# A change to a kernel

A Trainium2 kernel in raw Bass. Each change is traced through the code before it is run; then its result is given, and at the end why.

## The inputs

From the reference program:

~~~python
kernel_name = 'mk_xattn_seq_d4_seqx_r4_5b8101'
~~~

The reference program's inputs, by name, type and shape:

~~~text
x: float32 [32, 128, 256]
ctx_1024: float32 [32, 128, 256]
mask_SxS2_ik0: int32 [128, 128]
mask_Bx1x1xS2_if1: int32 [32, 1, 1, 128]
L0_xattn_Wq1: float32 [16, 256, 16]
L0_xattn_Wk1: float32 [16, 256, 16]
L0_xattn_Wv1: float32 [16, 256, 16]
L0_xattn_Wq2: float32 [16, 256, 16]
L0_xattn_Wk2: float32 [16, 256, 16]
L0_xattn_Wv2: float32 [16, 256, 16]
L0_xattn_ln1_g: float32 [256]
L0_xattn_ln1_b: float32 [256]
L0_xattn_ln2_g: float32 [256]
L0_xattn_ln2_b: float32 [256]
L0_xattn_ln3_g: float32 [256]
L0_xattn_ln3_b: float32 [256]
L0_xattn_fc1_w: float32 [256, 256]
L0_xattn_fc1_b: float32 [256]
L0_xattn_fc2_w: float32 [256, 256]
L0_xattn_fc2_b: float32 [256]
L1_xattn_self_wq: float32 [256, 256]
L1_xattn_self_bq: float32 [256]
L1_xattn_self_wk: float32 [256, 256]
L1_xattn_self_bk: float32 [256]
L1_xattn_self_wv: float32 [256, 256]
L1_xattn_self_bv: float32 [256]
L1_xattn_self_wo: float32 [256, 256]
L1_xattn_self_bo: float32 [256]
L1_xattn_cross_wq: float32 [256, 256]
L1_xattn_cross_bq: float32 [256]
L1_xattn_cross_wk: float32 [256, 256]
L1_xattn_cross_bk: float32 [256]
L1_xattn_cross_wv: float32 [256, 256]
L1_xattn_cross_bv: float32 [256]
L1_xattn_cross_wo: float32 [256, 256]
L1_xattn_cross_bo: float32 [256]
L1_xattn_ff_w1: float32 [256, 1024]
L1_xattn_ff_b1: float32 [1024]
L1_xattn_ff_w2: float32 [1024, 256]
L1_xattn_ff_b2: float32 [256]
L1_xattn_n1_g: float32 [256]
L1_xattn_n1_b: float32 [256]
L1_xattn_n2_g: float32 [256]
L1_xattn_n2_b: float32 [256]
L1_xattn_n3_g: float32 [256]
L1_xattn_n3_b: float32 [256]
L2_xattn_Wq: float32 [256, 1024]
L2_xattn_bq: float32 [1024]
L2_xattn_Wk: float32 [256, 1024]
L2_xattn_bk: float32 [1024]
L2_xattn_Wv: float32 [256, 1024]
L2_xattn_bv: float32 [1024]
L2_xattn_Wo: float32 [1024, 256]
L2_xattn_bo: float32 [256]
L2_xattn_gamma: float32 [256]
L2_xattn_beta: float32 [256]
L3_xattn_W_qkv: float32 [768, 256]
L3_xattn_b_qkv: float32 [768]
L3_xattn_W_o: float32 [256, 256]
L3_xattn_b_o: float32 [256]
L3_xattn_ln_gamma: float32 [256]
L3_xattn_ln_beta: float32 [256]
~~~

## The kernel

This version passes the check below. Parts that the changes do not touch are left out, as marked.

~~~python
from contextlib import ExitStack
import numpy as np
import concourse.bass as bass
from concourse import mybir
ALU = mybir.AluOpType
ACT = mybir.ActivationFunctionType
AX_X = mybir.AxisListType.X
F32 = mybir.dt.float32
F32R = mybir.dt.float32r
BF16 = mybir.dt.bfloat16
I32 = mybir.dt.int32
P = 128
BATCH, SEQ, D, HEADS = 32, 128, 256, 16
KC = D // P
DK, DK2 = 16, 64
FF0, FF1 = 256, 1024
LANES = 8
# ... lines 18 to 22 left out
BIG = 2.0 ** 100
EPS = 1e-5
WIDE = 4
MASKED_BY_LENGTH = (0, 1)
# ... lines 27 to 33 left out
COLUMN_BIASES = [("f0", FF0), ("q2", D), ("k2", D), ("q3", D), ("k3", D), ("f1", FF1),
# ... lines 35 to 41 left out
    at, out = 0, {}
# ... lines 43 to 46 left out
W_AT, W_COLS = {}, 0
# ... lines 48 to 50 left out
CB_AT, CB_COLS = offsets(COLUMN_BIASES, lambda n: n // P)
ROW_AT, ROW_COLS = offsets(ROWS)
CONSTS = [("ident", P), ("causal", P), ("khead", 4), ("qhead", HU), ("iota", P)]
C_AT, C_COLS = offsets(CONSTS)
LN_OF = {("att", 0): "ln0", ("att", 1): "ln1", ("ff", 1): "lnf", ("att", 2): "ln2", ("att", 3): "ln3",
# ... lines 56 to 60 left out
def att(n):
    return n // LANES % ATTS
def batch(n):
    return n // (LANES * ATTS) * LANES + n % LANES
def slot(b, a):
# ... lines 66 to 79 stand in the diff
        orders[engine].append((round(at * 1000), item))
    def tile(at, reader, *item):
        put("PE", at, *item)
        put(reader, at + AFTER_PE, *item)
# ... lines 84 to 90 stand in the diff
        tile(n + o["XT"], "ACT", "XT", XT_FOR_ATT[a], b)
        if XT_FOR_ATT[a] in ADDED_AFTER_XT:
            put("POOL", n + o["XT"] + 0.15, "add", XT_FOR_ATT[a], b)
        if a == WIDE:
            for h in range(2):
                u = 2 * n + h
                tile(n + o["Q"][h], "ACT", "Q", n, h)
                tile(n + o["K"][h], "DVE", "K", n, h)
                tile(n + o["V"][h], "DVE", "V", n, h)
# ... lines 100 to 105 left out
                    tile(n + o["TP"][h] + 0.01 * r, "ACT", "TP", u, r)
                tile(n + o["PV"][h], "ACT", "PVW", u)
            tile(n + o["E3"], "DVE", "E3", n)
# ... lines 109 to 125 stand in the diff
        for h in range(2):
            u = 2 * n + h
            steps.setdefault(n + S_STEP[h], {})["S"] = u
# ... lines 129 to 133 left out
        tile(n + o["MT"], "DVE", "MT", n)
        tile(n + o["PV"], "ACT", "PV", n)
        tile(n + o["E1"], "DVE", "E1", n)
        if a in NO_OUT_WEIGHT:
            put("POOL", n + o["residual"], "residual", n)
            norm(n + o["LN"], "att", n)
        else:
            tile(n + o["E2"], "ACT", "E2", n)
# ... lines 142 to 148 stand in the diff
            put("POOL", n + o["XF"] + 0.15, "add", j, b)
            for c in range(1 if a == 1 else 2):
                tile(n + o["F1"] + 0.02 * c, "ACT", "F1", n, c)
            tile(n + o["F2"][a], "DVE", "F2", n)
# ... lines 153 to 167 stand in the diff
    out = []
    for it in ORDER["PE"]:
        if it[0] == "ST" and it[step_part] is not None:
# ... lines 171 to 176 left out
    for it in ORDER["PE"]:
# ... lines 178 to 184 left out
INDEX = {
    "tile": pick("PE", ON_TILES),
    "tile_act": pick("ACT", ON_TILES),
    "tile_dve": pick("DVE", ON_TILES),
# ... lines 189 to 199 left out
    "e2": [it[1] for it in pick("PE", {"E2"})],
    "context": [it for it in pick("ACT", {"PV", "PVW"})],
    "residual": [it[1] for it in pick("POOL", {"residual"})],
# ... lines 203 to 208 stand in the diff
    "batch": list(range(BATCH)),
    "wide": [it[1] for it in pick("DVE", {"sums"})],
# ... lines 211 to 217 stand in the diff
    for it in INDEX["tile"]:
        if it[0] in ("Q", "K", "V"):
# ... lines 220 to 226 left out
def place_probabilities(count):
# ... lines 228 to 230 left out
    for it in ORDER["ACT"]:
        if it[0] == "exp":
            n = it[1] // 2
            key, until = ("exp", it[1]), ("TP", it[1], 1) if wide(n) else ("PV", n)
# ... lines 235 to 243 left out
def build(nc, x, ctx_in, mask_ss, mask_bs, weights, col_bias, row_vec, consts, out):
    with ExitStack() as stack:
        def sb(name, shape, dt=F32):
            return stack.enter_context(nc.sbuf_tensor(name, shape, dt))
        def ring(count, name, shape, dt=F32):
            return [sb(f"{name}{i}", shape, dt) for i in range(count)]
        def sem(name):
            return stack.enter_context(nc.semaphore(name))
        W = sb("W", [P, W_COLS])
        RV = sb("RV", [P, ROW_COLS])
        CB = sb("CB", [P, CB_COLS])
        ident, ident_b = sb("ident", [P, P]), sb("ident_b", [P, P], BF16)
        causal_b, mask_ss_b = sb("causal_b", [P, P], BF16), sb("mask_ss_b", [P, P], BF16)
        ones_b, iota = sb("ones_b", [P, P], BF16), sb("iota", [P, P])
        half = sb("half", [P, 1])
        spare, own, q_rows = sb("spare", [P, 2]), sb("own", [P, 2]), sb("q_rows", [P, 4, 2])
        spare_row, at_row = sb("spare_row", [P, 1]), sb("at_row", [P, 4])
        q_scale, q_bias, k_ones = sb("q_scale", [P, 2]), sb("q_bias", [P, 4, 2, 2]), sb("k_ones", [P, 2, 2])
        key_bias = sb("key_bias", [P, BATCH])
        X, CT = ring(LANES, "X", [P, D]), ring(LANES, "CT", [P, D])
        seen0, seen1 = ring(LANES, "seen0_", [P, 1]), ring(LANES, "seen1_", [P, 1])
        c_in, CmT = ring(2, "c_in", [P, D]), ring(2, "CmT", [P, D])
        XT = ring(4, "XT", [P, D])
        Qx, Kx, K = ring(3, "Qx", [P, 2, D]), ring(3, "Kx", [P, 2, D]), ring(2, "K", [P, D])
# ... lines 268 to 274 stand in the diff
        q0 = ring(2, "q0_", [P, 2, P])
# ... lines 276 to 286 stand in the diff
        w_in = {name: sem(f"w_{name}") for name, _ in WEIGHTS}
        rows_in, rows_late_in, cols_in, consts_in, masks_in = (sem("rows_in"), sem("rows_late_in"), sem("cols_in"),
                                                               sem("consts_in"), sem("masks_in"))
        x_loaded, stored = [sem(f"x_loaded{i}") for i in range(LANES)], [sem(f"stored{i}") for i in range(LANES)]
        c_loaded, m_loaded = [sem(f"c_loaded{i}") for i in range(2)], [sem(f"m_loaded{i}") for i in range(2)]
        ready_act, ready_dve = sem("ready_act"), sem("ready_dve")
        setup = sem("setup")
        tile_full, tile_act, tile_dve = sem("tile_full"), sem("tile_act"), sem("tile_dve")
        s_scores, t_scores = sem("s_scores"), sem("t_scores")
        maxima = sem("maxima")
# ... lines 297 to 311 stand in the diff
            n = dict(WEIGHTS)[name]
            return W[:, W_AT[name] + k * n + a:W_AT[name] + k * n + b]
        def row(name, n=D):
            return RV[:, ROW_AT[name]:ROW_AT[name] + n]
        def bias(name, c):
            return CB[:, CB_AT[name] + c:CB_AT[name] + c + 1]
        def done(kind, key):
            return AT[kind][key] + 1
        def waiter(eng):
            passed = {}
            def once(s, value):
                if passed.get(s, 0) < value:
                    eng.wait_ge(s, value)
                    passed[s] = value
            return once
        def tile_of(it):
            return M[AT["tile"][it] % TILES]
        def on_ring(buffers, kind, key):
            return buffers[AT[kind][key] % len(buffers)]
        def lane(b):
            return b % LANES
        def heads(mask):
            return mask.unsqueeze(1).to_broadcast([mask.shape[0], 4, P])
        def chunks(ap):
            return ap.rearrange("p (c t) -> p c t", t=P)
        block = stack.enter_context(nc.Block())
        @block.sync
        def _(sp):
# ... lines 340 to 361 left out
            sp.dma_start(RV[:, early:ROW_COLS],
                         row_vec[0:1, early:ROW_COLS].to_broadcast([P, ROW_COLS - early])).then_inc(rows_late_in, 16)
# ... lines 364 to 366 left out
            for kind, b in ORDER["SP"]:
                if kind == "x":
# ... lines 369 to 375 stand in the diff
                        sp.wait_ge(mask_done, done("batch", b - 2))
# ... lines 377 to 383 stand in the diff
        @block.tensor
        def _(pe):
            once = waiter(pe)
            def evicted(it):
                if it in AT["tile_act"]:
                    once(tile_act, done("tile_act", it))
                else:
                    once(tile_dve, done("tile_dve", it))
# ... lines 392 to 395 left out
            def free_scores(part, u):
                before = BANK_BEFORE[(part, u)]
# ... lines 398 to 407 left out
            def turn(dst, src, n):
                for i in range(n):
                    last = pe.transpose(dst[:, i * P:(i + 1) * P], src[:, i * P:(i + 1) * P], ident[:, :])
                return last
# ... lines 412 to 419 left out
            def by_tokens(it, name, parts, n, at=0):
                once(w_in[name], 16)
                product(tile_of(it)[:, 0:n], parts,
                        [weight(name, k, at, at + n) for k in range(len(parts))]).then_inc(tile_full, 1)
            def split(src, count):
                return [src[:, k * P:(k + 1) * P] for k in range(count)]
# ... lines 426 to 469 left out
            for it in ORDER["PE"]:
# ... lines 471 to 473 left out
                if kind == "XT":
                    _, j, b = it
                    if j == 0:
# ... lines 477 to 494 stand in the diff
                    if a in (0, 2):
# ... lines 496 to 502 stand in the diff
                        src = CT[lane(b)]
                    if kind == "K":
# ... lines 505 to 571 left out
                    turn(tile_of(it), on_ring(nmax, "narrow", n), 1).then_inc(tile_full, 1)
# ... lines 573 to 608 left out
                    turn(tile_of(it), on_ring(OT, "context", ("PV", n)), 4).then_inc(tile_full, 1)
# ... lines 610 to 639 left out
        def _(act):
# ... lines 641 to 645 left out
            at = C_AT["causal"]
            act.activation(causal_b[:, :], Pr[0][:, at:at + P], ACT.Copy).then_inc(ready_act, 1)
            act.wait_ge(cols_in, 16)
            for it in ORDER["ACT"]:
# ... lines 650 to 652 left out
                if kind == "XT":
                    _, j, b = it
                    i = AT["xt"][(j, b)]
                    if i >= len(XT):
                        act.wait_ge(tile_full, done("tile", XT_LAST[INDEX["xt"][i - len(XT)]]))
                    act.activation(XT[i % len(XT)][:, :], tile_of(it)[:, 0:D], ACT.Copy).then_inc(tile_act, 1)
                elif kind == "CT":
                    b = it[1]
# ... lines 661 to 666 stand in the diff
                    i = AT["narrow"][n]
                    if i >= len(K):
                        before = INDEX["narrow"][i - len(K)]
                        act.wait_ge(keys_done, done("keys", before))
                        if att(before) in MASKED_BY_LENGTH:
                            act.wait_ge(tile_full, done("tile", ("L", before)))
# ... lines 673 to 679 left out
                elif kind == "Q":
# ... lines 681 to 683 left out
                    if a == WIDE:
                        i = AT["s_unit"][2 * n + h]
                        before = [u for u in INDEX["s_unit"][max(0, i - 3):i] if wide(u // 2)]
                        if before:
                            act.wait_ge(s_scores, done("s_unit", before[-1]))
# ... lines 689 to 691 left out
                        last.then_inc(tile_act, 1)
                        continue
                    i, q = AT["narrow"][n], on_ring(Qx, "narrow", n)
# ... lines 695 to 700 stand in the diff
                                                  ACT.Identity, bias=q_bias[:, which, c, half_of:half_of + 1],
                                                  scale=q_scale[:, half_of:half_of + 1])
                    last.then_inc(tile_act, 1)
# ... lines 704 to 710 left out
                elif kind == "exp":
# ... lines 712 to 715 left out
                    if wide(u // 2):
                        act.wait_ge(maxima, done("max", u))
                        nm = on_ring(nmax_w, "wide", u)
                        for i in range(HU):
                            last = act.activation(p[:, i * P:(i + 1) * P], SC[u % 2][:, i * P:(i + 1) * P], ACT.Exp,
                                                  bias=nm[:, i:i + 1])
# ... lines 722 to 729 left out
                elif kind == "TP":
                    _, u, r = it
                    p, freed_by = Pr[P_HOME[("turned", u)]], P_FREED_BY[("turned", u)]
                    if freed_by is not None:
                        act.wait_ge(tile_full, done("tile", freed_by))
                    act.activation(p[:, r * 512:(r + 1) * 512], tile_of(it)[:, :], ACT.Copy).then_inc(tile_act, 1)
                elif kind in ("PV", "PVW"):
                    i, o = AT["context"][it], on_ring(OT, "context", it)
# ... lines 738 to 750 stand in the diff
                    if i >= len(OnT):
                        act.wait_ge(tile_full, done("tile", ("E3", INDEX["e2"][i - len(OnT)])))
                    act.activation(on_ring(OnT, "e2", n)[:, :], tile_of(it)[:, 0:D], ACT.Copy).then_inc(tile_act, 1)
# ... lines 754 to 759 stand in the diff
                        last = act.activation(H[:, (4 * c + j) * P:(4 * c + j + 1) * P],
                                              tile_of(it)[:, j * P:(j + 1) * P], ACT.Relu if a == 1 else ACT.Gelu,
                                              bias=bias("f0" if a == 1 else "f1", 4 * c + j))
                    last.then_inc(tile_act, 1)
        @block.vector
        def _(dve):
            once = waiter(dve)
# ... lines 767 to 777 left out
            dve.tensor_copy(iota[:, :], table("iota", P))
# ... lines 779 to 800 left out
            for which, a in enumerate((2, 3, 5)):
                at = CB_AT[f"q{a}"]
                dve.tensor_tensor(q_bias[:, 1 + which, :, :], CB[:, at:at + 2].unsqueeze(2).to_broadcast([P, 2, 2]),
                                  q_scale[:, :].unsqueeze(1).to_broadcast([P, 2, 2]), ALU.mult)
            at = CB_AT["q4"]
# ... lines 806 to 809 left out
            for i in range(2):
                dve.memset(nmax[i][:, :], 0.0)
                dve.memset(q0[i][:, :, :], 0.0)
                dve.memset(mask_i[i][:, :], 0)
# ... lines 814 to 840 stand in the diff
                    dve.wait_ge(m_loaded[b % 2], 16 * (b // 2 + 1))
                    if b >= 3:
                        dve.wait_ge(t_scores, done("t_unit", 2 * slot(b - 3, 3) + 1))
                    dve.tensor_scalar(mask_row[b % 3][:, :], mask_i[b % 2][:, :], 0.0, -BIG, ALU.is_equal,
                                      ALU.mult).then_inc(mask_done, 1)
                elif kind == "K":
                    _, n, h = it
                    i = AT["s_unit"][2 * n + h]
                    before = [u for u in INDEX["s_unit"][max(0, i - 3):i] if wide(u // 2)]
                    if before:
                        dve.wait_ge(s_scores, done("s_unit", before[-1]))
                    at = CB_AT["k4"] + 4 * h
# ... lines 853 to 866 stand in the diff
                    for half_of in range(2):
                        last = dve.scalar_tensor_tensor(
# ... lines 869 to 871 left out
                    last.then_inc(tile_dve, 1)
                elif kind == "V":
                    _, n, h = it
                    if att(n) == WIDE:
                        i = AT["wide"][2 * n + h]
                        if i >= 2:
                            dve.wait_ge(tile_full, done("tile", ("PVW", INDEX["wide"][i - 2])))
                        dve.tensor_copy(V64[h][:, :], tile_of(it)[:, :]).then_inc(tile_dve, 1)
# ... lines 880 to 903 stand in the diff
                    k = on_ring(Kx, "narrow", n)
                    for half_of in range(2):
# ... lines 906 to 934 left out
                    dve.tensor_reduce(on_ring(wsum, "wide", u)[:, :],
                                      Pr[P_HOME[("exp", u)]][:, :].rearrange("p (h t) -> p h t", t=P), AX_X,
                                      ALU.add).then_inc(wide_sum, 1)
# ... lines 938 to 941 left out
                elif kind == "E1":
# ... lines 943 to 948 left out
                    if i >= len(O):
                        before = INDEX["e1"][i - len(O)]
# ... lines 951 to 961 left out
                    else:
                        last = dve.tensor_tensor(o, t[:, :, 0:DK], r, ALU.mult)
                    last.then_inc(tile_dve, 1)
# ... lines 965 to 979 stand in the diff
                                                        scalar=seen0[lane(b)][:, 0:1], in1=X[lane(b)][:, :],
                                                        op0=ALU.mult, op1=ALU.add)
                    else:
                        last = dve.tensor_tensor(y[:, :], tile_of(it)[:, 0:D], X[lane(b)][:, :], ALU.add)
                    last.then_inc(tile_dve, 1)
                elif kind == "LN":
                    _, what, n = it
                    key, a = (what, n), att(n)
                    if what == "att" and a in NO_OUT_WEIGHT:
                        dve.wait_ge(summed, done("residual", n))
                    else:
                        dve.wait_ge(tile_dve, done("tile_dve", ("E3" if what == "att" else "F2", n)))
# ... lines 992 to 1009 stand in the diff
                                             in1=row(LN_OF[(what, att(n))] + "b"), op0=ALU.mult,
                                             op1=ALU.add).then_inc(normed, 1)
        @block.gpsimd
        def _(pool):
            once = waiter(pool)
            once(ready_act, 1)
            once(ready_dve, 1)
            zero = pool.to_reg(0.0)
            for it in ORDER["POOL"]:
# ... lines 1019 to 1033 stand in the diff
                    pool.wait_ge(tile_act, done("tile_act", ("K", n, 0)))
                    i, k, kx = AT["narrow"][n], on_ring(K, "narrow", n), on_ring(Kx, "narrow", n)
                    if i >= len(Kx):
                        pool.wait_ge(t_scores, done("t_unit", 2 * INDEX["narrow"][i - len(Kx)] + 1))
# ... lines 1038 to 1043 left out
                elif kind == "mask":
                    u = it[1]
                    pool.wait_ge(probs, done("exp", u))
# ... lines 1047 to 1067 stand in the diff
                    key = it[1:]
# ... lines 1069 to 1078 stand in the diff
                        pool.wait_ge(g0_half, done("add_g0", b))
                    pool.wait_ge(tile_full, done("tile", ("XT", j, b)))
                    pool.tensor_tensor(X_b[:, :], X_b[:, :], g0_seen[:, :] if name == "g0" else row(name),
                                       ALU.add).then_inc(added, 1)
# ... lines 1083 to 1086 left out
                    pool.tensor_tensor(p, p, on_ring(wrec, "wide", u)[:, :].unsqueeze(2).to_broadcast([P, HU, P]),
                                       ALU.mult).then_inc(wide_norm, 1)
# ... lines 1089 to 1142 left out
~~~

## The check

Each version is built for the chip and then run in the instruction-level simulator with its race detector on. The run must end, and the outputs must be finite and agree with the reference within bounds. A version can fail by a data race, a semaphore race, a deadlock, NaN or inf, wrong values, a read of memory that it has not written, or a refusal by the build. The simulator fills memory that was never written with NaN and refuses most reads of bytes that still belong to an earlier tile.

## Change 1, to the kernel above

~~~diff
--- before.py
+++ after.py
@@ -66,14 +66,17 @@
     return b // LANES * LANES * ATTS + a * LANES + b % LANES
 def wide(n):
     return att(n) == WIDE
-NARROW = dict(XT=-1.20, SM=-1.25, K=-0.92, Q=-0.86, L=-0.42, V=0.30, CT=0.40, MT=0.86, PV=2.66, E1=3.20, E2=3.54,
-              E3=3.74, XF=4.40, F1=4.62, F2={1: 4.90, 3: 5.10},
-              seen0=-1.15, keys=-0.88, q0=-0.78, mask_row=-0.30, residual=3.30, LN=3.40, SF=0.14)
+NARROW = dict(XT=-1.14, CM=-1.10, CT=-1.92, K=-0.94, Q=-0.88, L=-0.64, V=0.28, MT=0.93, PV=2.62, E1=3.20, E2=3.54,
+              E3=3.72, XF=4.24, F1=4.40, F2={1: 4.66, 3: 4.95}, seen0=-1.0, context=-1.75, keys=-0.80, q0=-0.86,
+              mask_row=-0.30, residual=3.32, LN=3.84)
 BROAD = dict(XT=-0.595, Q=(-0.23, 0.18), K=(-0.14, 0.32), S=(0.0, 0.59), V=(0.05, 0.64), TP=(0.73, 1.14),
              PV=(0.95, 1.27), E3=1.42, sums=(0.16, 0.76), scale=(0.25, 0.85))
+V_BIAS_AT = {2: 9.32, 3: 10.32, 4: 11.32, 5: 12.32}
 S_STEP, T_STEP = (0.0, 0.5), (1.5, 2.0)
-AFTER_PE, AFTER_SCORES = 0.03, 0.12
-LN_END = 0.25
+AFTER_PE, AFTER_SCORES = 0.03, 0.19
+LN_END = 0.22
+def by_pool(norm):
+    return norm[0] == "ff" and att(norm[1]) == 1
 def make_orders():
     orders = {"PE": [], "ACT": [], "DVE": [], "POOL": [], "SP": []}
     def put(engine, at, *item):
@@ -84,7 +87,11 @@
     def norm(at, what, n):
         put("DVE", at, "LN", what, n)
         put("POOL", at + 0.01, "rstd", what, n)
-        put("DVE", at + LN_END, "LN end", what, n)
+        if by_pool((what, n)):
+            put("ACT", at + 0.12, "normalise", what, n)
+            put("POOL", at + 0.18, "affine", what, n)
+        else:
+            put("DVE", at + LN_END, "LN end", what, n)
     steps = {}
     for n in range(SLOTS):
         a, b, o = att(n), batch(n), (BROAD if wide(n) else NARROW)
@@ -109,17 +116,18 @@
             norm(n + o["E3"] + 0.06, "att", n)
             continue
         if a == 0:
-            put("DVE", n + o["seen0"], "seen0", b)
+            put("DVE", n + o["seen0"], "largest0", b)
+            put("POOL", n + o["seen0"] + 0.08, "seen0", b)
+        if a == 1:
             tile(n + o["CT"], "ACT", "CT", b)
-        if a == 1:
-            put("POOL", n + o["SM"] - 0.20, "token mask", n)
-            tile(n + o["SM"], "DVE", "SM", n)
+            put("POOL", n + o["context"], "context", b)
+            tile(n + o["CM"], "ACT", "CM", b)
         if a == 3:
             put("DVE", n + o["mask_row"], "mask row", n)
         tile(n + o["K"], "ACT", "K", n, 0)
         put("POOL", n + o["keys"], "keys", n)
         tile(n + o["Q"], "ACT", "Q", n, 0)
-        tile(n + o["V"], "ACT" if a in (0, 1) else "DVE", "V", n, 0)
+        tile(n + o["V"], "ACT" if a in (0, 1, 2) else "DVE", "V", n, 0)
         if a in MASKED_BY_LENGTH:
             put("POOL", n + o["q0"], "q0", n)
             tile(n + o["L"], "DVE", "L", n)
@@ -142,7 +150,8 @@
             tile(n + o["E3"], "DVE", "E3", n)
             norm(n + o["E3"] + 0.06, "att", n)
         if a == 0:
-            put("DVE", n + o["LN"] + LN_END + 0.01, "seen1", b)
+            put("DVE", n + o["LN"] + LN_END + 0.02, "largest1", b)
+            put("POOL", n + o["LN"] + LN_END + 0.08, "seen1", b)
         if a in XT_FOR_FF:
             j = XT_FOR_FF[a]
             tile(n + o["XF"], "ACT", "XT", j, b)
@@ -153,15 +162,21 @@
             norm(n + o["F2"][a] + 0.05, "ff", n)
     for at, parts in steps.items():
         put("PE", at, "ST", parts.get("S"), parts.get("T"))
+    for a, at in V_BIAS_AT.items():
+        if a == WIDE:
+            put("DVE", at, "v bias wide", a)
+        else:
+            tile(at, "DVE", "VT", a)
+        tile(at + 0.40, "DVE", "VB", a)
     for b in range(BATCH):
         if b >= LANES:
             put("SP", slot(b - LANES, 5) + 4.2, "x", b)
-        put("SP", slot(b, 0) - 1.5 if b >= 2 else -9, "c", b)
+        put("SP", slot(b, 1) - 3 if b >= 2 else -9, "c", b)
         put("SP", slot(b, 3) - 3, "mask", b)
         put("SP", slot(b, 5) + 3.8, "store", b)
     return {engine: [it for _, it in sorted(items, key=lambda e: e[0])] for engine, items in orders.items()}
 ORDER = make_orders()
-ON_TILES = {"XT", "CT", "SM", "K", "Q", "V", "L", "MT", "PV", "PVW", "E1", "E2", "E3", "F1", "F2", "TP"}
+ON_TILES = {"VT", "VB", "XT", "CT", "CM", "K", "Q", "V", "L", "MT", "PV", "PVW", "E1", "E2", "E3", "F1", "F2", "TP"}
 def pick(engine, kinds):
     return [it for it in ORDER[engine] if it[0] in kinds]
 def scored(step_part):
@@ -203,6 +218,7 @@
     "norm": [it[1:] for it in pick("DVE", {"LN"})],
     "rstd": [it[1:] for it in pick("POOL", {"rstd"})],
     "norm_end": [it[1:] for it in pick("DVE", {"LN end"})],
+    "affine": [it[1:] for it in pick("POOL", {"affine"})],
     "add": [it[1:] for it in pick("POOL", {"add"})],
     "add_g0": [it[2] for it in pick("POOL", {"add"}) if it[1] == 2],
     "ff": [it[1] for it in pick("PE", {"F2"})],
@@ -211,7 +227,8 @@
 }
 AT = {k: {key: i for i, key in enumerate(v)} for k, v in INDEX.items()}
 BANK_BEFORE = score_bank_users()
-assert INDEX["norm"] == INDEX["rstd"] == INDEX["norm_end"] and INDEX["length"] == INDEX["q0"]
+assert INDEX["norm"] == INDEX["rstd"] and INDEX["norm_end"] == [key for key in INDEX["norm"] if not by_pool(key)]
+assert INDEX["affine"] == [it[1:] for it in pick("ACT", {"normalise"})] and INDEX["length"] == INDEX["q0"]
 assert INDEX["narrow"] == INDEX["keys"] == INDEX["e1"]
 def last_on_pe():
     last = {}
@@ -268,7 +285,7 @@
         V16 = ring(3, "V16_", [P, HEADS, 32])
         Pr = ring(4, "Pr", [P, 8 * P])
         OT = ring(3, "OT", [P, 4 * P])
-        O, OnT, Y, xc = ring(1, "O", [P, D]), ring(1, "OnT", [P, D]), ring(1, "Y", [P, D]), ring(2, "xc", [P, D])
+        O, OnT, Y, xc = ring(1, "O", [P, D]), ring(1, "OnT", [P, D]), ring(2, "Y", [P, D]), ring(2, "xc", [P, D])
         H = sb("H", [P, FF1])
         Qw, Kw, V64 = sb("Qw", [P, 4 * P]), sb("Kw", [P, 4 * P]), ring(2, "V64_", [P, 4 * P])
         nmax, nmax_w = ring(2, "nmax", [P, P]), ring(2, "nmax_w", [P, HU])
@@ -276,11 +293,12 @@
         ne, cnt, crec, lval = sb("ne", [P, P]), sb("cnt", [P, 1]), sb("crec", [P, 1]), sb("lval", [P, 1])
         len_row = sb("len_row", [P, P])
         mask_i, mask_row = ring(2, "mask_i", [P, P], I32), ring(3, "mask_row", [P, P], BF16)
-        seen_diag = ring(2, "seen_diag", [P, P], BF16)
+        q_col = ring(2, "q_col", [P, KC])
         rec = ring(2, "rec", [P, HEADS])
         wsum, wrec = ring(2, "wsum", [P, HU]), ring(2, "wrec", [P, HU])
-        stats, mv, rstd = sb("stats", [P, 6]), sb("mv", [P, 2]), ring(2, "rstd", [P, 1])
-        absmax, g0_seen = ring(2, "absmax", [P, 1]), sb("g0_seen", [P, D])
+        stats, mv, rstd = sb("stats", [P, 6]), ring(2, "mv", [P, 2]), ring(2, "rstd", [P, 1])
+        shift, xn = ring(2, "shift", [P, 1]), [H[:, D:2 * D], H[:, 2 * D:3 * D]]
+        absmax, g0_seen = ring(4, "absmax", [P, 1]), sb("g0_seen", [P, D])
         index = sb("index", [P, 16])
         SC = [stack.enter_context(nc.psum_tensor(f"SC{i}", [P, 1024], F32)) for i in range(2)]
         M = [stack.enter_context(nc.psum_tensor(f"M{i}", [P, 512], F32)) for i in range(TILES)]
@@ -297,15 +315,19 @@
         probs, masked = sem("probs"), sem("masked")
         keys_done, all_masks_in, masks_turned, bias_done = (sem("keys_done"), sem("all_masks_in"), sem("masks_turned"),
                                                             sem("bias_done"))
+        q_first, normalised, affine_half, normed_pool, mean_done = (sem("q_first"), sem("normalised"), sem("affine_half"),
+                                                                    sem("normed_pool"), sem("mean_done"))
         q0_done, len_ne, len_cnt, len_rec, len_val, len_row_done, len_done = (
             sem("q0_done"), sem("len_ne"), sem("len_cnt"), sem("len_rec"), sem("len_val"), sem("len_row_done"),
             sem("len_done"))
+        v_bias_wide = sem("v_bias_wide")
         recip_done, summed = sem("recip_done"), sem("summed")
         stats_done, var_done, eps_done, rstd_done, centred, normed = (
             sem("stats_done"), sem("var_done"), sem("eps_done"), sem("rstd_done"), sem("centred"), sem("normed"))
         g0_half, added = sem("g0_half"), sem("added")
-        abs0, seen0_done, abs1, seen1_done, diag_done = (sem("abs0"), sem("seen0_done"), sem("abs1"),
-                                                         sem("seen1_done"), sem("diag_done"))
+        cm_done = sem("cm_done")
+        abs0, seen0_done, abs1, seen1_done = (sem("abs0"), sem("seen0_done"), sem("abs1"),
+                                                         sem("seen1_done"))
         mask_done = sem("mask_done")
         wide_sum, wide_rec, wide_norm = sem("wide_sum"), sem("wide_rec"), sem("wide_norm")
         def weight(name, k, a, b):
@@ -369,7 +391,7 @@
                     sp.wait_ge(stored[lane(b)], 16 * (b // LANES))
                     load_x(b)
                 elif kind == "c" and b >= 2:
-                    sp.wait_ge(tile_full, done("tile", ("CT", b - 2)))
+                    sp.wait_ge(tile_full, done("tile", ("CM", b - 2)))
                     sp.dma_start(c_in[b % 2][:, :], ctx_in[b, :, :]).then_inc(c_loaded[b % 2], 16)
                 elif kind == "mask":
                     if b >= 2:
@@ -377,7 +399,7 @@
                     sp.dma_start(mask_i[b % 2][0:P:32, :],
                                  mask_bs[b:b + 1, :].to_broadcast([4, P])).then_inc(m_loaded[b % 2], 16)
                 elif kind == "store":
-                    sp.wait_ge(normed, done("norm", ("att", slot(b, 5))))
+                    sp.wait_ge(normed, done("norm_end", ("att", slot(b, 5))))
                     sp.dma_start(out[b, :, :], X[lane(b)][:, :]).then_inc(stored[lane(b)], 16)
             for b in range(BATCH - LANES, BATCH):
                 sp.wait_ge(stored[lane(b)], 16 * ROUNDS)
@@ -477,18 +499,30 @@
                         pe.wait_ge(x_loaded[lane(b)], 16 * (b // LANES + 1))
                     else:
                         what, a = XT_AFTER[j]
-                        pe.wait_ge(normed, done("norm", (what, slot(b, a))))
+                        if by_pool((what, slot(b, a))):
+                            pe.wait_ge(normed_pool, done("affine", (what, slot(b, a))))
+                        else:
+                            pe.wait_ge(normed, done("norm_end", (what, slot(b, a))))
                     turn(tile_of(it), X[lane(b)], KC).then_inc(tile_full, 1)
                 elif kind == "CT":
                     b = it[1]
                     pe.wait_ge(c_loaded[b % 2], 16 * (b // 2 + 1))
                     turn(tile_of(it), c_in[b % 2], KC).then_inc(tile_full, 1)
-                elif kind == "SM":
-                    n = it[1]
-                    once(ready_dve, 1)
-                    pe.wait_ge(diag_done, done("batch", batch(n)))
-                    pe.matmul(tile_of(it)[:, 0:P], ones_b[:, :], seen_diag[batch(n) % 2][:, :], start=True,
-                              stop=True).then_inc(tile_full, 1)
+                elif kind == "CM":
+                    b = it[1]
+                    pe.wait_ge(cm_done, done("batch", b))
+                    turn(tile_of(it), c_in[b % 2], KC).then_inc(tile_full, 1)
+                elif kind == "VT":
+                    once(rows_late_in, 16)
+                    turn(tile_of(it), row(f"v{it[1]}"), KC).then_inc(tile_full, 1)
+                elif kind == "VB":
+                    a = it[1]
+                    if a == WIDE:
+                        pe.wait_ge(v_bias_wide, 1)
+                        by_tokens(it, "o4", split(Qw, 4) + split(Kw, 4), D)
+                    else:
+                        evicted(("VT", a))
+                        by_tokens(it, f"o{a}", split(Qw, KC), D)
                 elif kind in ("K", "V"):
                     _, n, c = it
                     a, b = att(n), batch(n)
@@ -496,7 +530,7 @@
                         evicted(("XT", XT_FOR_ATT[a], b))
                         src = on_ring(XT, "xt", (XT_FOR_ATT[a], b))
                     elif a == 1:
-                        evicted(("SM", n))
+                        evicted(("CM", b))
                         src = CmT[b % 2]
                     else:
                         evicted(("CT", b))
@@ -661,6 +695,20 @@
                     if b >= LANES:
                         act.wait_ge(tile_full, done("tile", ("V", slot(b - LANES, 5), 0)))
                     act.activation(CT[lane(b)][:, :], tile_of(it)[:, 0:D], ACT.Copy).then_inc(tile_act, 1)
+                elif kind == "CM":
+                    b = it[1]
+                    if b >= len(CmT):
+                        act.wait_ge(tile_full, done("tile", ("V", slot(b - len(CmT), 1), 0)))
+                    act.activation(CmT[b % 2][:, :], tile_of(it)[:, 0:D], ACT.Copy).then_inc(tile_act, 1)
+                elif kind == "normalise":
+                    key = it[1:]
+                    i = AT["affine"][key]
+                    act.wait_ge(mean_done, i + 1)
+                    if i >= 2:
+                        act.wait_ge(normed_pool, i - 1)
+                    j = AT["norm"][key] % 2
+                    act.activation(xn[i % 2], on_ring(Y, "norm", key)[:, :], ACT.Identity, bias=shift[i % 2][:, 0:1],
+                                   scale=rstd[j][:, 0:1]).then_inc(normalised, 1)
                 elif kind == "K":
                     n = it[1]
                     a, k = att(n), on_ring(K, "narrow", n)
@@ -695,6 +743,12 @@
                     if i >= len(Qx):
                         act.wait_ge(t_scores, done("t_unit", 2 * INDEX["narrow"][i - len(Qx)] + 1))
                     which = {0: 0, 1: 0, 2: 1, 3: 2, 5: 3}[a]
+                    if a in MASKED_BY_LENGTH:
+                        i = AT["q0"][n]
+                        if i >= 2:
+                            act.wait_ge(q0_done, i - 1)
+                        act.activation(q_col[i % 2][:, :], chunks(tile_of(it)[:, 0:D])[:, :, 0], ACT.Copy,
+                                       scale=DK ** -0.5).then_inc(q_first, 1)
                     for half_of in range(2):
                         for c in range(KC):
                             last = act.activation(q[:, half_of, c * P:(c + 1) * P], tile_of(it)[:, c * P:(c + 1) * P],
@@ -738,13 +792,7 @@
                     if i >= len(OT):
                         before = INDEX["context"][i - len(OT)]
                         act.wait_ge(tile_full, done("tile", ("E1", before[1]) if before[0] == "PV" else ("E3", before[1] // 2)))
-                    if kind == "PV":
-                        last = act.activation(o[:, :], tile_of(it)[:, :], ACT.Copy)
-                    else:
-                        for t in range(4):
-                            last = act.activation(o[:, t * P:(t + 1) * P], tile_of(it)[:, t * P:(t + 1) * P],
-                                                  ACT.Identity, bias=bias("v4", 4 * (it[1] % 2) + t))
-                    last.then_inc(tile_act, 1)
+                    act.activation(o[:, :], tile_of(it)[:, :], ACT.Copy).then_inc(tile_act, 1)
                 elif kind == "E2":
                     n = it[1]
                     i = AT["e2"][n]
@@ -754,6 +802,8 @@
                 elif kind == "F1":
                     _, n, c = it
                     a, i = att(n), AT["ff"][n]
+                    if a == 3:
+                        once(normed_pool, LANES * (batch(n) // LANES + 1))
                     if i:
                         act.wait_ge(tile_full, done("tile", ("F2", INDEX["ff"][i - 1])))
                     for j in range(2 if a == 1 else 4):
@@ -814,27 +864,46 @@
             dve.wait_ge(masks_in, 16)
             dve.tensor_scalar(mask_ss_b[:, :], Pr[1][:, 0:P].bitcast(I32), 0.0, -BIG, ALU.is_equal, ALU.mult)
             dve.wait_ge(masks_turned, 1)
+            dve.tensor_scalar(iota[:, :], iota[:, :], -1.0 / BIG, None, ALU.mult)
             dve.tensor_copy(key_bias[:, :], M[TILES - 1][:, 0:BATCH]).then_inc(ready_dve, 1)
+            def free_sum(key):
+                i = AT["norm"][key]
+                if i >= len(Y):
+                    before = INDEX["norm"][i - len(Y)]
+                    if by_pool(before):
+                        once(normalised, done("affine", before))
+                    else:
+                        once(centred, done("norm_end", before))
             for it in ORDER["DVE"]:
                 kind = it[0]
                 if kind in ON_TILES:
                     dve.wait_ge(tile_full, done("tile", it))
-                if kind == "seen0":
+                if kind == "largest0":
                     b = it[1]
                     dve.wait_ge(x_loaded[lane(b)], 16 * (b // LANES + 1))
-                    dve.tensor_reduce(absmax[0][:, :], X[lane(b)][:, :], AX_X, ALU.max,
+                    if b >= 2:
+                        once(seen0_done, b - 1)
+                    dve.tensor_reduce(absmax[b % 2][:, :], X[lane(b)][:, :], AX_X, ALU.max,
                                       apply_absolute_value=True).then_inc(abs0, 1)
-                    dve.wait_ge(abs0, done("batch", b))
-                    dve.tensor_scalar(seen0[lane(b)][:, :], absmax[0][:, :], 0.0, None,
-                                      ALU.is_gt).then_inc(seen0_done, 1)
-                elif kind == "seen1":
+                elif kind == "largest1":
                     b = it[1]
-                    dve.wait_ge(normed, done("norm", ("att", slot(b, 0))))
-                    dve.tensor_reduce(absmax[1][:, :], X[lane(b)][:, :], AX_X, ALU.max,
+                    dve.wait_ge(normed, done("norm_end", ("att", slot(b, 0))))
+                    if b >= 2:
+                        once(seen1_done, b - 1)
+                    dve.tensor_reduce(absmax[2 + b % 2][:, :], X[lane(b)][:, :], AX_X, ALU.max,
                                       apply_absolute_value=True).then_inc(abs1, 1)
-                    dve.wait_ge(abs1, done("batch", b))
-                    dve.tensor_scalar(seen1[lane(b)][:, :], absmax[1][:, :], 0.0, None,
-                                      ALU.is_gt).then_inc(seen1_done, 1)
+                elif kind == "VT":
+                    dve.tensor_copy(Qw[:, 0:D], tile_of(it)[:, 0:D]).then_inc(tile_dve, 1)
+                elif kind == "v bias wide":
+                    at = CB_AT["v4"]
+                    dve.wait_ge(tile_full, done("tile", ("VB", 3)))
+                    dve.tensor_copy(chunks(Qw[:, :]), CB[:, at:at + 4].unsqueeze(2).to_broadcast([P, 4, P]))
+                    dve.tensor_copy(chunks(Kw[:, :]),
+                                    CB[:, at + 4:at + 8].unsqueeze(2).to_broadcast([P, 4, P])).then_inc(v_bias_wide, 1)
+                elif kind == "VB":
+                    r = row(f"o{it[1]}")
+                    dve.wait_ge(rows_late_in, 16)
+                    dve.tensor_tensor(r, tile_of(it)[:, 0:D], r, ALU.add).then_inc(tile_dve, 1)
                 elif kind == "mask row":
                     n = it[1]
                     b = batch(n)
@@ -853,14 +922,6 @@
                     dve.tensor_tensor(chunks(Kw[:, :]), chunks(tile_of(it)[:, :]),
                                       CB[:, at:at + 4].unsqueeze(2).to_broadcast([P, 4, P]),
                                       ALU.add).then_inc(tile_dve, 1)
-                elif kind == "SM":
-                    b = batch(it[1])
-                    dve.wait_ge(tile_act, done("tile_act", ("CT", b)))
-                    if b >= len(CmT):
-                        dve.wait_ge(tile_full, done("tile", ("V", slot(b - len(CmT), 1), 0)))
-                    dve.tensor_tensor(chunks(CmT[b % 2][:, :]), chunks(CT[lane(b)][:, :]),
-                                      tile_of(it)[:, 0:P].unsqueeze(1).to_broadcast([P, KC, P]),
-                                      ALU.mult).then_inc(tile_dve, 1)
                 elif kind == "MT":
                     n = it[1]
                     q = on_ring(Qx, "narrow", n)
@@ -880,24 +941,18 @@
                         continue
                     i = AT["narrow"][n]
                     dve.wait_ge(tile_full, done("tile", ("PV", INDEX["narrow"][i - 3])))
-                    once(rows_late_in, 16)
-                    dve.tensor_tensor(on_ring(V16, "narrow", n)[:, :, 0:DK],
-                                      tile_of(it)[:, 0:D].rearrange("p (h d) -> p h d", d=DK),
-                                      row(f"v{att(n)}").rearrange("p (h d) -> p h d", d=DK),
-                                      ALU.add).then_inc(tile_dve, 1)
+                    dve.tensor_copy(on_ring(V16, "narrow", n)[:, :, 0:DK],
+                                    tile_of(it)[:, 0:D].rearrange("p (h d) -> p h d", d=DK)).then_inc(tile_dve, 1)
                 elif kind == "L":
                     n = it[1]
-                    dve.tensor_scalar(ne[:, :], tile_of(it)[:, 0:P], spare_row[:, 0:1], None,
-                                      ALU.not_equal).then_inc(tile_dve, 1)
+                    dve.tensor_scalar(ne[:, :], tile_of(it)[:, 0:P], spare_row[:, 0:1], -1.0 / BIG, ALU.not_equal,
+                                      ALU.mult).then_inc(tile_dve, 1)
                     dve.wait_ge(tile_dve, done("tile_dve", it))
                     dve.tensor_reduce(cnt[:, :], ne[:, :], AX_X, ALU.add).then_inc(len_cnt, 1)
                     dve.wait_ge(len_cnt, done("length", n))
-                    dve.reciprocal(crec[:, :], cnt[:, :]).then_inc(len_rec, 1)
-                    dve.wait_ge(len_rec, done("length", n))
-                    dve.scalar_tensor_tensor(out=lval[:, :], in0=crec[:, :], scalar=-BIG, in1=cnt[:, :], op0=ALU.mult,
-                                             op1=ALU.mult).then_inc(len_val, 1)
+                    dve.reciprocal(lval[:, :], cnt[:, :]).then_inc(len_val, 1)
                     dve.wait_ge(len_val, done("length", n))
-                    dve.tensor_scalar(len_row[:, :], iota[:, :], cnt[:, 0:1], lval[:, 0:1], ALU.is_ge,
+                    dve.tensor_scalar(len_row[:, :], iota[:, :], cnt[:, 0:1], lval[:, 0:1], ALU.is_le,
                                       ALU.mult).then_inc(len_row_done, 1)
                     dve.wait_ge(len_row_done, done("length", n))
                     dve.wait_ge(keys_done, done("keys", n))
@@ -965,15 +1020,14 @@
                 elif kind == "E3":
                     n = it[1]
                     dve.wait_ge(added, done("add", (XT_FOR_ATT[att(n)], batch(n))))
-                    if AT["norm"][("att", n)]:
-                        once(centred, AT["norm"][("att", n)])
+                    free_sum(("att", n))
                     dve.tensor_tensor(on_ring(Y, "norm", ("att", n))[:, :], tile_of(it)[:, 0:D],
                                       X[lane(batch(n))][:, :], ALU.add).then_inc(tile_dve, 1)
                 elif kind == "F2":
                     n = it[1]
                     a, b = att(n), batch(n)
                     dve.wait_ge(added, done("add", (XT_FOR_FF[a], b)))
-                    once(centred, AT["norm"][("ff", n)])
+                    free_sum(("ff", n))
                     y = on_ring(Y, "norm", ("ff", n))
                     if a == 1:
                         last = dve.scalar_tensor_tensor(out=y[:, :], in0=tile_of(it)[:, 0:D],
@@ -992,18 +1046,27 @@
                     y, name = on_ring(Y, "norm", key), LN_OF[(what, a)]
                     dve.bn_stats(stats[:, :], y[:, :]).then_inc(stats_done, 1)
                     dve.wait_ge(stats_done, done("norm", key))
-                    dve.bn_aggr(mv[:, :], stats[:, :]).then_inc(var_done, 1)
+                    i = AT["norm"][key]
+                    m = mv[i % 2]
+                    if i >= 2:
+                        once(rstd_done, i - 1)
+                        if by_pool(INDEX["norm"][i - 2]):
+                            before = INDEX["norm"][i - 2]
+                            once(normalised, done("affine", before))
+                    dve.bn_aggr(m[:, :], stats[:, :]).then_inc(var_done, 1)
                     dve.wait_ge(var_done, done("norm", key))
-                    dve.tensor_scalar(on_ring(rstd, "norm", key)[:, :], mv[:, 1:2], EPS, None,
+                    dve.tensor_scalar(on_ring(rstd, "norm", key)[:, :], m[:, 1:2], EPS, None,
                                       ALU.add).then_inc(eps_done, 1)
+                    if by_pool(key):
+                        continue
                     once(rows_in if ROW_AT[name + "g"] < ROW_AT["v2"] else rows_late_in, 16)
-                    dve.scalar_tensor_tensor(out=on_ring(xc, "norm", key)[:, :], in0=y[:, :], scalar=mv[:, 0:1],
+                    dve.scalar_tensor_tensor(out=on_ring(xc, "norm", key)[:, :], in0=y[:, :], scalar=m[:, 0:1],
                                              in1=row(name + "g"), op0=ALU.subtract,
                                              op1=ALU.mult).then_inc(centred, 1)
                 elif kind == "LN end":
                     _, what, n = it
                     key, b = (what, n), batch(n)
-                    dve.wait_ge(centred, done("norm", key))
+                    dve.wait_ge(centred, done("norm_end", key))
                     dve.wait_ge(rstd_done, done("norm", key))
                     dve.scalar_tensor_tensor(out=X[lane(b)][:, :], in0=on_ring(xc, "norm", key)[:, :],
                                              scalar=on_ring(rstd, "norm", key)[:, 0:1],
@@ -1019,15 +1082,14 @@
                 kind = it[0]
                 if kind == "q0":
                     n = it[1]
-                    pool.wait_ge(tile_act, done("tile_act", ("Q", n, 0)))
-                    i, q = AT["q0"][n], on_ring(Qx, "narrow", n)
+                    i = AT["q0"][n]
+                    pool.wait_ge(q_first, done("q0", n))
                     if i >= 2:
                         pool.wait_ge(tile_full, done("tile", ("L", INDEX["q0"][i - 2])))
                     for c in range(KC):
-                        dst = on_ring(q0, "q0", n)[:, c, :].rearrange("p (e x s) -> p e x s", x=2, s=DK)
-                        last = pool.tensor_tensor(
-                            dst[:, :, :, 2 + c], q[:, :, c * P:c * P + 1].rearrange("p x o -> p o x")
-                            .to_broadcast([P, 4, 2]), q_rows[:, :, :], ALU.mult)
+                        dst = on_ring(q0, "q0", n)[:, c, :].rearrange("p (g s) -> p g s", s=DK)[:, :, 2 + c]
+                        last = pool.tensor_scalar(dst, q_rows[:, :, :].rearrange("p e x -> p (e x)"),
+                                                  q_col[i % 2][:, c:c + 1], None, ALU.mult)
                     last.then_inc(q0_done, 1)
                 elif kind == "keys":
                     n = it[1]
@@ -1047,21 +1109,33 @@
                     p = Pr[P_HOME[("exp", u)]][:, :].rearrange("p (h t) -> p h t", t=P)
                     pool.affine_select(p, p, [[0, HU], [1, P]], ALU.is_ge, zero, base=0,
                                        channel_multiplier=-1).then_inc(masked, 1)
-                elif kind == "token mask":
-                    n = it[1]
-                    b = batch(n)
+                elif kind == "seen0":
+                    b = it[1]
+                    pool.wait_ge(abs0, done("batch", b))
+                    pool.tensor_scalar(seen0[lane(b)][:, :], absmax[b % 2][:, :], 0.0, None,
+                                       ALU.is_gt).then_inc(seen0_done, 1)
+                elif kind == "seen1":
+                    b = it[1]
+                    pool.wait_ge(abs1, done("batch", b))
+                    pool.tensor_scalar(seen1[lane(b)][:, :], absmax[2 + b % 2][:, :], 0.0, None,
+                                       ALU.is_gt).then_inc(seen1_done, 1)
+                elif kind == "context":
+                    b = it[1]
                     pool.wait_ge(seen1_done, done("batch", b))
-                    if b >= 2:
-                        pool.wait_ge(tile_full, done("tile", ("SM", slot(b - 2, 1))))
-                    pool.tensor_scalar(seen_diag[b % 2][:, :], ident_b[:, :], seen1[lane(b)][:, 0:1], None,
-                                       ALU.mult).then_inc(diag_done, 1)
+                    pool.wait_ge(tile_full, done("tile", ("CT", b)))
+                    pool.tensor_scalar(c_in[b % 2][:, :], c_in[b % 2][:, :], seen1[lane(b)][:, 0:1], None,
+                                       ALU.mult).then_inc(cm_done, 1)
                 elif kind == "residual":
                     n = it[1]
                     b, key = batch(n), ("att", n)
                     pool.wait_ge(tile_dve, done("tile_dve", ("E1", n)))
                     i = AT["norm"][key]
                     if i >= len(Y):
-                        pool.wait_ge(centred, i - len(Y) + 1)
+                        before = INDEX["norm"][i - len(Y)]
+                        if by_pool(before):
+                            pool.wait_ge(normalised, done("affine", before))
+                        else:
+                            pool.wait_ge(centred, done("norm_end", before))
                     pool.tensor_tensor(on_ring(Y, "norm", key)[:, :], on_ring(O, "e1", n)[:, :], X[lane(b)][:, :],
                                        ALU.add).then_inc(summed, 1)
                 elif kind == "rstd":
@@ -1069,10 +1143,27 @@
                     pool.wait_ge(eps_done, done("norm", key))
                     r = on_ring(rstd, "norm", key)
                     pool.tensor_tensor(r[:, :], r[:, :], half[:, :], ALU.pow).then_inc(rstd_done, 1)
+                    if by_pool(key):
+                        i = AT["affine"][key]
+                        pool.wait_ge(rstd_done, done("rstd", key))
+                        if i >= 2:
+                            pool.wait_ge(normalised, i - 1)
+                        pool.tensor_scalar(shift[i % 2][:, :], mv[AT["norm"][key] % 2][:, 0:1], r[:, 0:1], -1.0, ALU.mult,
+                                           ALU.mult).then_inc(mean_done, 1)
+                elif kind == "affine":
+                    key = it[1:]
+                    b, i, name = batch(key[1]), AT["affine"][key], LN_OF[(key[0], att(key[1]))]
+                    once(rows_in, 16)
+                    pool.wait_ge(normalised, i + 1)
+                    pool.tensor_tensor(xn[i % 2], xn[i % 2], row(name + "g"), ALU.mult).then_inc(affine_half, 1)
+                    pool.wait_ge(affine_half, i + 1)
+                    pool.tensor_tensor(X[lane(b)][:, :], xn[i % 2], row(name + "b"), ALU.add).then_inc(normed_pool, 1)
                 elif kind == "add":
                     _, j, b = it
                     name, X_b = ADDED_AFTER_XT[j], X[lane(b)]
                     once(rows_in if name == "g0" else rows_late_in, 16)
+                    if name[0] == "o":
+                        once(tile_dve, done("tile_dve", ("VB", int(name[1]))))
                     if name == "g0":
                         pool.tensor_tensor(g0_seen[:, :], row("g0"), seen0[lane(b)][:, 0:1].to_broadcast([P, D]),
                                            ALU.mult).then_inc(g0_half, 1)
~~~

### Trace

1. The hunks in order.
   - Timetable: new times, a `V_BIAS_AT` table, `by_pool` (feed-forward norms at a=1).
   - `norm`: those norms go to ACT `normalise` and Pool `affine`.
   - Per-slot items: SM and token mask become Pool `context` and tile CM; `seen0`/`seen1` split into DVE and Pool parts; V of a=2 moves to ACT.
   - VT/VB tiles and SP times; INDEX and asserts.
   - Buffers: Y ring 2, `q_col`, mv ring 2, `shift`, `xn` inside H, `absmax` ring 4; seven new semaphores, one removed.
   - SP: c waits on CM; store uses `norm_end`.
   - PE: CM, VT, VB, `normed_pool`.
   - ACT: CM, normalise, `q_col`, PVW without bias, F1 wait.
   - DVE: scaled `iota`, `free_sum`, largest0/1, VT/VB, plain V, rewritten L, LN.
   - Pool: q0, seen, context, residual, shift, affine, add.

2. Asserts. `LN end` trails LN by a constant 0.22 and `rstd` by 0.01, so filtered orders match. `normalise` (+0.12) and `affine` (+0.18) keep one order. `done("norm_end", key)` therefore matches `centred` and `normed`, which only non-Pool norms increment. The printed waits on those two semaphores were all moved.

3. Does `xn` inside H collide with F1/F2? `xn` is H columns 256:512 and 512:768; F1 at a=1 writes columns 0:256. F1 at a=3 writes all 1024. In round 0 it first does `once(normed_pool, LANES * (batch(n) // LANES + 1))`, value 8: all eight affines of slots 8 to 15 have read `xn`. Round 3 waits for 32, the last value. In reverse, slot 56's normalise overwrites what F2 of slot 31 reads. F1 of slot 56, earlier on ACT, waits for `F2` of `INDEX["ff"][i - 1]`, slot 31. That wait closes it.

4. Norm rings. Times near a=1: ff(n-1) LN at n+3.71, att n at 3.84 with its end at 4.06, ff n at 4.71. For att 17 (20.78), i-2 is ff 15 (19.71), a Pool norm.
   - `free_sum` waits `normalised` for it, so Y is free.
   - `mv` waits `rstd_done` ≥ i-1 and, for a Pool norm, `normalised`; the same wait covers `rstd`, which ACT reads as scale.
   - `shift[i % 2]` waits `normalised` ≥ i-1; `xn[i % 2]` waits `normed_pool` ≥ i-1; at i=2 both ask for 1, the i=0 user.
   - `xc` is read by LN end before the LN two later: the closest LN pairs are 0.13 apart, and no third LN falls inside 0.22.
   
   Pool reads `mv` after `eps_done`, which DVE issues after waiting `var_done`. The value is y·rstd − mean·rstd, then gain and bias: the same norm.

5. X of a Pool norm. `affine` writes X after `normalised`, so after F2's read of X. PE's next XT waits `normed_pool`; Pool's following add waits for that XT. Affine waits only `rows_in`; the order of ROWS is left out. Should lnf be late, PE's VT at 9.32 waits `rows_late_in`, and the first affine, 12.89, follows PE tiles later than it through `tile_full`. Closed either way.

6. `seen0` is now written by Pool; does F2 on DVE read it early? DVE waits `added` for the g0 add, and Pool's add follows `tile_full` of an XT that followed att norm a=1, whose LN end waited `rstd_done` from a Pool instruction after the write. For reuse, Pool waits `abs0`, issued by DVE after the old F2. `absmax[b % 2]` waits `seen0_done` ≥ b-1, exactly user b-2; `seen1` likewise in slots 2 and 3.

7. Context. Pool waits CT's `tile_full` before scaling `c_in` in place; PE's CM waits `cm_done`; SP reloads after CM of b-2, at slot−3.10 against −3. CmT waits for V of b-2, which follows K on PE. Scaling token rows before the transpose equals the old column product. DMA to Pool order passes through PE's `c_loaded` wait.

8. Removing SM removes PE's `once(ready_dve, 1)`. Does PE now read unwritten setup data? Pool holds `ready_dve` before every q0, L waits q0, and the L work on DVE lies after all its setup. VT uses a transpose of loaded data only, and CM one of `c_in` as Pool scaled it. The remaining PE waits are left out, yet slot 0 already preceded the first SM at slot 8.

9. V-bias fold. VT turns the broadcast row into columns holding v, Qw takes 256 columns, VB forms v·Wo, and DVE adds it to row o. VT3 overwrites Qw only after `tile_full` of VT3, issued after VB2 on PE, where matmuls complete in order, as the Trainium skill states for TensorE. The wide fill waits VB3; VB4 waits `v_bias_wide` and uses 8 chunks of Qw and Kw, columns v4 0..7 as the old PVW bias did. VT5 follows VB4. VB5 at 12.72 is long before wide Q at 31.77, whose ACT write waits a later PE tile. Pool's add of o2..o5 waits the VB eviction. Probabilities sum to one, so folding is exact up to rounding. ACT's V branch for a=2 is left out; its plain copy for a=0,1 is now also right for a=2.

10. Length. `ne` is 0 or −2^-100, `cnt` = −k·2^-100, all normal numbers. `iota` becomes −t·2^-100, so `is_le` means t ≥ k. `lval` is −2^100/k, at least 2^93 in magnitude for k ≤ 128, still killing exp. k=0 would be infinite, but the old formula gave inf·0, a NaN, and passed, so k ≥ 1. The scaled `iota` precedes `ready_dve`; Pool's q0, then L, order it before DVE's read. Its own in-place read follows a wait on `masks_turned`; the setup waits between are left out.

11. q0. `q_col` is 0.25 times token 0; the old form took Qx half x, scaled and biased. Equality needs `q_rows` to select the own half; its fill is left out, though `own` and `at_row` have the shapes for it. The destination's g is (e x) flattened, 8 groups of 16, same column 2+c. `q_col` reuse waits `q0_done` ≥ i-1. The reused name `i` is not read afterwards in the printed lines.

12. Hang? Pool q0 (−0.86) waits ACT Q (−0.85), whose waits include T at −1.00 and an older q0. Affine (4.89) waits normalise (4.83), which waits Pool's shift (4.72). Each other new wait checked points to an earlier timetable entry.

13. Legality and space: no new Pool operand is PSUM; ACT takes pointer scale and bias as it does for Q. SBUF grows about 0.6 KiB; the total is not formable, as WEIGHTS and ROWS are left out. ACT's use of `once` rests on a definition in left-out lines.

14. Weighing: no certain fault was met. The residual risks are the unseen `q_rows`, space, and ACT's `once`. The riskiest new access is `xn` in H, closed by F1's `once(normed_pool, ...)` and F1's wait on the previous F2. The forecast is a pass.

Verdict before the run: it passes the check (chance of passing: 77 in 100).

### Result

The version passed the check. It also gave the right result on a Trainium2 chip.

## Why change 1 passed

A near version deadlocked:

~~~text
DeadlockException: Deadlock detected!
simulate(): machine quiescent with 8 timeline(s) still parked — deadlock:
  Core 0: PL waits for ACT, ACT waits for PL.
  Core 0: PL is stuck at I-35087 (TensorTensor, kernel.py:1139): normalised (Sem167) is 0 and must be >= 1. ACT I-20352 (Activation, kernel.py:710) would add 1, but ACT is stuck at it; 31 more instructions would add to it.
  Core 0: ACT is stuck at I-20352 (Activation, kernel.py:710): mean_done (Sem170) is 0 and must be >= 1. PL I-35096 (TensorScalarPtr, kernel.py:1151) would add 1, but comes 5 instructions after I-35087, where PL is stuck; 31 more instructions would add to it.
[cut]
~~~

From that version to this one:

~~~diff
--- before.py
+++ after.py
@@ -286,5 +286,5 @@
         Pr = ring(4, "Pr", [P, 8 * P])
         OT = ring(3, "OT", [P, 4 * P])
-        O, OnT, Y, xc = ring(1, "O", [P, D]), ring(1, "OnT", [P, D]), ring(1, "Y", [P, D]), ring(2, "xc", [P, D])
+        O, OnT, Y, xc = ring(1, "O", [P, D]), ring(1, "OnT", [P, D]), ring(2, "Y", [P, D]), ring(2, "xc", [P, D])
         H = sb("H", [P, FF1])
         Qw, Kw, V64 = sb("Qw", [P, 4 * P]), sb("Kw", [P, 4 * P]), ring(2, "V64_", [P, 4 * P])
@@ -708,5 +708,5 @@
                         act.wait_ge(normed_pool, i - 1)
                     j = AT["norm"][key] % 2
-                    act.activation(xn[i % 2], Y[0][:, :], ACT.Identity, bias=shift[i % 2][:, 0:1],
+                    act.activation(xn[i % 2], on_ring(Y, "norm", key)[:, :], ACT.Identity, bias=shift[i % 2][:, 0:1],
                                    scale=rstd[j][:, 0:1]).then_inc(normalised, 1)
                 elif kind == "K":
@@ -869,6 +869,6 @@
             def free_sum(key):
                 i = AT["norm"][key]
-                if i:
-                    before = INDEX["norm"][i - 1]
+                if i >= len(Y):
+                    before = INDEX["norm"][i - len(Y)]
                     if by_pool(before):
                         once(normalised, done("affine", before))
@@ -1131,6 +1131,6 @@
                     pool.wait_ge(tile_dve, done("tile_dve", ("E1", n)))
                     i = AT["norm"][key]
-                    if i:
-                        before = INDEX["norm"][i - 1]
+                    if i >= len(Y):
+                        before = INDEX["norm"][i - len(Y)]
                         if by_pool(before):
                             pool.wait_ge(normalised, done("affine", before))
~~~

The place that could most easily break is Pool's `residual`, which writes `Y` early, at n + 3.32, while its norm starts at n + 3.84. The `normalise` of a Pool norm needs the `shift` (−mean·rstd) that a later Pool instruction makes.

Take slots 8 and 9. The norms start in the order att 8 (11.84), ff 8 (12.71), att 9 (12.84). Pool's queue has the residual of slot 9 at 12.32 and the `rstd` item of ff 8, which ends by incrementing `mean_done`, at 12.72.

With one `Y`, the near version took `INDEX["norm"][i - 1]`, so the residual of att 9 waited for `normalised` of ff 8. ACT's `normalise` waits for `mean_done`, which Pool gives only after that residual. The message shows this circle: PL stuck at I-35087 with `normalised` 0, ACT stuck at I-20352 with `mean_done` 0, and I-35096 five instructions behind I-35087. That the slots are 8 and 9 is likely, since `NO_OUT_WEIGHT` is left out.

`ring(2, "Y", [P, D])` with `before = INDEX["norm"][i - len(Y)]` makes the residual wait for att 8 instead. That is `centred`, given by DVE at 11.84 without that Pool shift. The `normalise` line reads `on_ring(Y, "norm", key)`, so buffer and wait agree. The rule, that an engine's queue cannot pass a blocked wait, comes from the message and the skill's strict FIFO for GpSimd.

The trace in hindsight. Step 4 came closest: its order of norms two apart is what saves the kernel. But it applied it to `free_sum` at att 17, and step 12, the hang check, never worked through `residual`, the instruction that hung in the near version. The outcome was right with that risk covered only by "Each other new wait checked".

Step 4 is false in "the closest LN pairs are 0.13 apart": ff 15 is at 19.71 and att 16 at 16 + 3.72 + 0.06 = 19.78, so 0.07.

Steps 9, 11 and 13 rested partly on left-out lines: the V branch for a=2, the fill of `q_rows`, the space total and ACT's `once`. The simulator and chip results settle these for the inputs run.

To carry over. When a norm is split so that Pool produces what ACT consumes, compare every Pool wait on ACT's result with the queue place of the Pool instruction feeding it, using the buffer's ring length to find which earlier norm the wait names.
